# A change to a kernel

A Trainium2 kernel in raw Bass. Each change is traced through the code before it is run; then its result is given, and at the end why.

## The inputs

From the reference program:

~~~python
kernel_name = 'mk_cond_seq_d2_seqx_r4_d7d582'
~~~

The reference program's inputs, by name, type and shape:

~~~text
x: float32 [2, 1024, 256]
cond_1024: float32 [2, 256]
L0_cond_W_mod: float32 [256, 1536]
L0_cond_b_mod: float32 [1536]
L0_cond_W_qkv: float32 [256, 3072]
L0_cond_W_out: float32 [1024, 256]
L0_cond_b_out: float32 [256]
L0_cond_W1: float32 [256, 1024]
L0_cond_b1: float32 [1024]
L0_cond_W2: float32 [1024, 256]
L0_cond_b2: float32 [256]
L1_cond_norm_g: float32 [256]
L1_cond_norm_b: float32 [256]
L1_cond_Wq: float32 [256, 256]
L1_cond_bq: float32 [256]
L1_cond_Wk: float32 [256, 256]
L1_cond_bk: float32 [256]
L1_cond_Wv: float32 [256, 256]
L1_cond_bv: float32 [256]
L1_cond_emb_W: float32 [256, 512]
L1_cond_emb_b: float32 [512]
L1_cond_sn_g: float32 [256]
L1_cond_sn_b: float32 [256]
L1_cond_out_W: float32 [256, 256]
L1_cond_out_b: float32 [256]
~~~

## The kernel

This version passes the check below. Parts that the changes do not touch are left out, as marked.

~~~python
from contextlib import ExitStack
import concourse.bass as bass
from concourse import mybir
F32 = mybir.dt.float32
F32R = mybir.dt.float32r
ACT = mybir.ActivationFunctionType
ALU = mybir.AluOpType
AX = mybir.AxisListType
P = 128
B, T, D = 2, 1024, 256
KD = D // P
TT = T // P
CH = 512
NC = T // CH
TPC = CH // P
HEADS, DH = 16, 64
PAIRS = HEADS // 2
MLP = 1024
MB = MLP // P
# ... lines 20 to 22 left out
STEPS = NC * TT
# ... lines 24 to 28 left out
DMA_CREDIT = 16
RING_PRO = 6 + 2 + 16
# ... lines 31 to 36 stand in the diff
    2: [("max", 1, 3), ("proj", 0)],
    3: [("max", 1, 4), ("proj", 1)],
# ... lines 39 to 51 left out
BESIDE_W2 = [("proj", k) for k in (0, 1, 4, 2, 3, 5)] + [("vt", 0), ("vt", 1)]
# ... lines 53 to 69 left out
def wait_alone(eng, sem, value, tick):
    eng.wait_ge(sem, value)
    eng.sem_inc(tick, 1)
def ln_seq(b, k):
    if k == 0:
        return (b - 1) * 4 + 1 if b else 0
    return b * 4 + k + (1 if b < B - 1 else 0)
# ... lines 77 to 80 left out
        bank, before = self.k % 2, self.base + self.k // 2
# ... lines 82 to 89 left out
def dit_kernel(nc, x, cond, W_mod, b_mod, W_qkv, W_out, b_out, W1, b1, W2, b2,
               norm_g, norm_b, Wq, bq, Wk, bk, Wv, bv, emb_W, emb_b, sn_g, sn_b, out_W, out_b, out):
    with ExitStack() as ctx:
        place = [(nc.sbuf_base + 31) // 32 * 32]
        def at(name, shape, dt, offset):
            return nc.alloc_sbuf_tensor_at(name, shape, dt, offset=offset)
# ... lines 96 to 102 left out
        def sem(name):
            return ctx.enter_context(nc.semaphore(name))
# ... lines 105 to 110 left out
        b1c = sb("b1c", [P, MB])
# ... lines 112 to 120 left out
        xs = sb("xs", [P, TT, D])
        xnh = sb("xnh", [P, KD, T], F32R)
        xn = at("xn", [P, KD, T], F32, place[0])
# ... lines 124 to 129 stand in the diff
        Wo = sb("Wo", [P, PAIRS, D])
        wraw = sb("wraw", [P, KD, 3, P])
        wh = sb("wh", [P, KD, 3, P], F32R)
        wl = sb("wl", [P, KD, 3, P], F32R)
        xh_next = at("xh_next", [P, TT, D], F32, place[0])
# ... lines 135 to 140 stand in the diff
        qvbias = at("qvbias", [P, 2 * D], F32, place[0])
        rec = sb("rec", [P, CH])
        mpart = sb("mpart", [P, 8, 2])
        mx = sb("mx", [P, 8])
        ml = sb("ml", [P, TPC, 2, 2], F32R)
        mrow = sb("mrow", [4, CH], F32R)
        pb0 = place[0]
# ... lines 148 to 172 stand in the diff
        sc = at("sc", [P, B, KD], F32, k1 + 16384 + 32)
        cols = at("cols", [P, 16], F32, k1 + 16384 + 64)
        mc = at("mc", [P, 16, B], F32, k1 + 16384 + 128)
        lnp = at("lnp", [P, 4, KD], F32, k1 + 16384 + 256)
        gb = at("gb", [P, 2, D], F32, k1 + 16384 + 512)
        scb = at("scb", [P, B, KD, P], F32, k1 + 16384 + 4096)
        ps = ctx.enter_context(nc.psum_tensor("ps", [P, 8, 512], F32))
        st = [ps[:, 0:2, :], ps[:, 2:4, :]]
        o_ps = ps[:, 4, :]
        small_ps = ps[:, 5, :]
        ring = [ps[:, 6, :], ps[:, 7, :]]
        y_ps = [ps[:, n, 0:D] for n in range(4)]
        early_ld, const_ld = sem("early_ld"), sem("const_ld")
        tick = sem("tick")
        wo_ld = sem("wo_ld")
        mask_a, mask_b, consts = sem("mask_a"), sem("mask_b"), sem("consts")
        silu_done, scb_done, msa_ps, msa_step, msa_done = (
            sem("silu_done"), sem("scb_done"), sem("msa_ps"), sem("msa_step"), sem("msa_done"))
        modps, mod_done, mod_step = sem("modps"), sem("mod_done"), sem("mod_step")
        x_ld, xn_ld = [sem("x_ld0"), sem("x_ld1")], [sem("xn_ld0"), sem("xn_ld1")]
        x_st = sem("x_st")
        stat_done, mv_done, veps_done, rstd_done, xhat_done = (
            sem("stat_done"), sem("mv_done"), sem("veps_done"), sem("rstd_done"), sem("xhat_done"))
        lnT_full, lnT_done, xnh_done, xnl_done = sem("lnT_full"), sem("lnT_done"), sem("xnh_done"), sem("xnl_done")
        w_ld, wh_done, w_done, neg_done = sem("w_ld"), sem("wh_done"), sem("w_done"), sem("neg_done")
        ring_full = [sem("ring_full0"), sem("ring_full1")]
        ring_free = [sem("ring_free0"), sem("ring_free1")]
        small_free, mT_full, sum_full = sem("small_free"), sem("mT_full"), sem("sum_full")
        lead_done, rest_done, vT_done = sem("lead_done"), sem("rest_done"), sem("vT_done")
        asm_ld = [sem("asm_ld0"), sem("asm_ld1")]
        mx_step, m_ld = sem("mx_step"), sem("m_ld")
        st_full, exp_done, pv_done, presum_done = sem("st_full"), sem("exp_done"), sem("pv_done"), sem("presum_done")
# ... lines 205 to 210 stand in the diff
        qv_full, qv_done, qsub_done, qexp_done, q_step, q_done = (
            sem("qv_full"), sem("qv_done"), sem("qsub_done"), sem("qexp_done"), sem("q_step"), sem("q_done"))
        qt_full, qt_done, ctx_full, ctx_done, ya_full, ya_done = (
            sem("qt_full"), sem("qt_done"), sem("ctx_full"), sem("ctx_done"), sem("ya_full"), sem("ya_done"))
        x_v = x.rearrange("b (t p) d -> b p t d", p=P)
        out_v = out.rearrange("b (t p) d -> b p t d", p=P)
        rows = "(k p) n -> p k n"
# ... lines 218 to 220 left out
        def _(sp):
            for h in range(2):
                sp.dma_start(xs[:, h * 4:h * 4 + 4, :], x_v[0, :, h * 4:h * 4 + 4, :]).then_inc(x_ld[h], 16)
            with nc.allow_non_contiguous_dma(reason="small vectors into columns"):
                for dst, src in ((cT[:, :, :], cond.rearrange("b (k p) -> p b k", p=P)),
                                 (cols[:, 0:12], b_mod.rearrange("(j p) -> p j", p=P)),
                                 (Wm[:, :, 0:2 * D], W_mod.rearrange(rows, p=P)[:, :, 0:2 * D])):
                    sp.dma_start(dst, src).then_inc(early_ld, 16)
            def load_w(b, p):
                g = b * PAIRS + p
                sp.wait_ge(w_done, g + 1)
                for k in range(KD):
                    sp.dma_start(wraw[:, k, :, :], wqkv_v[k, :, :, bass.ds(p * P, P)]).then_inc(w_ld, 16)
            def assemble(b, p, par, c):
                g = b * PAIRS + p
                cs = slice(c * CH, (c + 1) * CH)
                if c == 0:
                    sp.wait_ge(st_full, g * STEPS + ST_CREDIT - STEPS)
                sp.wait_ge(rest_done, g * 4 + 2 * c + 2)
                for h in range(2):
                    s = slice(h * DH, (h + 1) * DH)
                    to = ops[par][h]
                    for dst, src in ((to[0:DH, 0:2, cs], parts[s, 0:4:2, cs]),
                                     (to[DH:P, 0:2, cs], parts[s, 1:3, cs]),
                                     (to[0:DH, 2:4, cs], parts[s, 0:4:3, cs])):
                        sp.dma_start(dst.bitcast(F32), src.bitcast(F32)).then_inc(asm_ld[h], 16)
            def max_rows(b, p, par, c, used):
                sp.wait_ge(small_free, b * SMALL_B + used + 2)
# ... lines 249 to 253 left out
            with nc.allow_non_contiguous_dma(reason="small vectors into columns"):
                for dst, src in [(Wm[:, :, 2 * D:6 * D], W_mod.rearrange(rows, p=P)[:, :, 2 * D:6 * D]),
# ... lines 256 to 265 left out
                    sp.dma_start(dst, src).then_inc(const_ld, 16)
# ... lines 267 to 272 left out
            sp.dma_start(Wo[:, :, :], W_out.rearrange(rows, p=P)).then_inc(wo_ld, 16)
            for b in range(B):
# ... lines 275 to 286 left out
                for_pairs(sp, pair)
                sp.wait_ge(st_full, (b + 1) * PAIRS * STEPS + ST_CREDIT)
                sp.dma_start(W1s[:, :, :], W1.rearrange(rows, p=P)).then_inc(w1_ld, 16)
                if b < B - 1:
                    for h in range(2):
                        sp.wait_ge(sum_full, ((b + 1) * PAIRS - 1) * 2 + h + 1 + SUM_CREDIT)
                        sp.dma_start(x_next[:, h * 4:h * 4 + 4, :], x_v[b + 1, :, h * 4:h * 4 + 4, :]).then_inc(xn_ld[h], 16)
                sp.dma_start(W2s[:, :, :], W2.rearrange(rows, p=P)).then_inc(w2_ld, 16)
                sp.wait_ge(norm_done, (b + 1) * PAIRS * 2 + 1)
# ... lines 296 to 307 stand in the diff
                for h in range(2):
                    sp.wait_ge(resid_done, b * 24 + 16 + 4 * (h + 1))
                    sp.dma_start(out_v[b, :, h * 4:h * 4 + 4, :], xs[:, h * 4:h * 4 + 4, :]).then_inc(x_st, 16)
                sp.wait_ge(x_st, (b + 1) * 32)
                if b < B - 1:
                    for h in range(2):
                        sp.dma_start(xs[:, h * 4:h * 4 + 4, :], x_v[b + 1, :, h * 4:h * 4 + 4, :]).then_inc(x_ld[h], 16)
        @block.gpsimd
        def _(pool):
            g_ = nc.gpsimd
            g_.memset(ident[:, :], 0.0).then_inc(mask_a, 1)
            g_.memset(blockdiag[:, :], 1.0).then_inc(mask_a, 1)
            g_.memset(ones[:, :], 1.0).then_inc(mask_a, 1)
            g_.memset(nhalf[:, :], -0.5).then_inc(mask_a, 1)
            pool.wait_ge(mask_a, 4)
            g_.affine_select(out=ident[:, :], in_=ident[:, :], compare_op=ALU.not_equal, fill=1.0, base=0,
                             pattern=[[-1, P]], channel_multiplier=1).then_inc(mask_b, 1)
            bd = blockdiag[:, :].rearrange("p (c l) -> p c l", l=DH1)
            g_.affine_select(out=bd, in_=bd, compare_op=ALU.is_ge, fill=0.0, base=0,
                             pattern=[[-DH1, P // DH1], [0, DH1]], channel_multiplier=1).then_inc(mask_b, 1)
            pool.wait_ge(mask_b, 2)
            g_.affine_select(out=bd, in_=bd, compare_op=ALU.is_ge, fill=0.0, base=DH1 - 1,
                             pattern=[[DH1, P // DH1], [0, DH1]], channel_multiplier=-1).then_inc(consts, 1)
            def minus_ones(par, before):
# ... lines 332 to 339 stand in the diff
                    g_.tensor_scalar(veps[:, hs], mv[:, hs, 1], EPS, 1.0, ALU.add, ALU.mult).then_inc(veps_done, 1)
                    pool.wait_ge(veps_done, n + 1)
                    g_.tensor_tensor(rstd[:, hs], veps[:, hs], nhalf[:, :], ALU.pow).then_inc(rstd_done, 1)
            def split_w(b, p):
                g = b * PAIRS + p
                pool.wait_ge(w_ld, 32 * (g + 1))
                wait_alone(pool, vT_done, 2 * g + 1, tick)
                g_.tensor_copy(wh[:, :, :, :], wraw[:, :, :, :]).then_inc(wh_done, 1)
                pool.wait_ge(wh_done, g + 1)
                g_.tensor_tensor(wl[:, :, :, :], wraw[:, :, :, :], wh[:, :, :, :].bitcast(F32),
                                 ALU.subtract).then_inc(w_done, 1)
# ... lines 351 to 355 left out
            for b in range(B):
                def pair(p, par):
                    if not (isinstance(p, int) and p in (0, PAIRS - 1)):
                        split_w(b, p + 1)
                    elif p == PAIRS - 1 and b < B - 1:
                        split_w(b + 1, 0)
                    g = b * PAIRS + p
                    for s in range(STEPS):
                        c, t = divmod(s, TT)
                        if t == 0:
                            pool.wait_ge(sum_full, g * 2 + c - 1 + SUM_CREDIT)
                            continue
                        n = (g * 2 + c) * (TT - 1) + t
# ... lines 369 to 387 stand in the diff
            for s, n in ((exp_done, EXP_CREDIT), (pv_done, PV_CREDIT), (st_full, ST_CREDIT),
                         (presum_done, PRESUM_CREDIT), (sum_full, SUM_CREDIT), (asm_ld[0], DMA_CREDIT), (asm_ld[1], DMA_CREDIT),
                         (m_ld, DMA_CREDIT), (ring_free[0], 1), (ring_free[1], 1),
                         (small_free, 1), (mT_full, 1), (o_free, 1), (norm_done, 1), (y_free, 4),
                         (w_done, 1), (vT_done, 1), (qv_done, 4), (ya_done, 2)):
                dve.sem_inc(s, n)
            def first_modulation():
                dve.wait_ge(msa_ps, 1)
                for b in range(B):
                    v.tensor_tensor(mc[:, 0:4, b], ps[:, 0, 0:8].rearrange("p (j b) -> p j b", b=B)[:, :, b],
# ... lines 398 to 437 left out
            def scale_rows(b, k, h, src):
# ... lines 439 to 441 left out
                dve.wait_ge(rstd_done, n + 1)
# ... lines 443 to 446 left out
            def residual(b, j0, gate, t):
                j = b * 24 + j0 + t
                dve.wait_ge(y_full, j + 1)
                if j0 + t >= 2:
                    dve.wait_ge(resid_done, j - 1)
                v.tensor_tensor(rtmp[:, t % 2, :], y_ps[t % 4], rowbias[:, gate, :], ALU.add).then_inc(y_free, 1)
# ... lines 453 to 457 left out
            def normalise(b, p, c, used):
                g2 = (b * PAIRS + p) * 2 + c
                dve.wait_ge(sum_full, g2 + 1 + SUM_CREDIT)
                dve.wait_ge(norm_done, g2 + 1)
# ... lines 462 to 464 left out
                v.tensor_tensor(OT[:, bass.ds(p, 1), c * CH:(c + 1) * CH].rearrange("p o n -> p (o n)"), o_raw[:, :], rec[:, :],
                                ALU.mult).then_inc(norm_done, 1)
            def side(b, p, item, r):
                if item[0] == "proj":
                    k = item[1]
                    bank, before = r.take()
                    if k < 4:
                        dst, lead = (ql, qh) if k % 2 == 0 else (kl, kh)
                        cs = slice((k // 2) * CH, (k // 2 + 1) * CH)
                        dve.wait_ge(lead_done, (b * PAIRS + p) * 4 + k + 1)
                        v.tensor_tensor(dst[:, cs], ring[bank], lead[:, cs].bitcast(F32),
                                        ALU.subtract).then_inc(ring_free[bank], 1)
# ... lines 477 to 480 left out
                elif item[0] == "max":
# ... lines 482 to 488 left out
                    if item[2] == 7:
# ... lines 490 to 498 left out
                        v.tensor_tensor(ml[:, :, :, 1], mx_v, ml[:, :, :, 0].bitcast(F32),
                                        ALU.subtract).then_inc(mx_step, 1)
            def norm_rest(b, h):
                for k in range(KD):
                    dve.wait_ge(lnT_done, (ln_seq(b, 0) * 2 + h) * 2 + k + 1)
# ... lines 504 to 509 stand in the diff
            for h in range(2):
                scale_rows(0, 0, h, xs)
# ... lines 512 to 522 left out
            for b in range(B):
                next_ring = Ring((b + 1) * (RING_B // 2))
                def beside(*wanted):
                    for item in wanted:
                        if b < B - 1:
                            side(b + 1, 0, item, next_ring)
                def pair(p, par):
                    r = Ring(b * (RING_B // 2) + RING_PRO // 2 + p * (RING_IT // 2))
                    for s in range(STEPS):
                        for of_next, *item in side_items(p, s):
                            if item[0] == "sum":
                                if item[1] == 1:
                                    normalise(b, p - 1, 1, small_use(p, ("sum", 1)))
                                else:
# ... lines 537 to 544 stand in the diff
                        dve.wait_ge(xn_ld[h], (b + 1) * 16)
                        statistics(b + 1, 0, h, x_next)
                        scale_rows(b + 1, 0, h, x_next)
                first_norm_of_next(0)
# ... lines 549 to 554 stand in the diff
                    dve.wait_ge(resid_done, b * 24 + 4 * h + 4)
                    statistics(b, 1, h, xs)
                    scale_rows(b, 1, h, xs)
# ... lines 558 to 566 stand in the diff
                    statistics(b, 2, h, xs)
                    scale_rows(b, 2, h, xs)
                def add_bias(t):
                    dve.wait_ge(qv_full, b * 8 + t + 1)
                    v.tensor_tensor(QV[:, t, :], ps[:, t % 4, :], qvbias[:, :], ALU.add).then_inc(qv_done, 1)
                def heads_of(h):
                    return QV[:, h * 4:h * 4 + 4, 0:D].rearrange("p t (h d) -> p t h d", d=DH1)
                def of_head(x, h):
                    return x[:, h * 4:h * 4 + 4, :].unsqueeze(3).to_broadcast([P, 4, H1, DH1])
                def less_max(h):
# ... lines 577 to 580 left out
                    v.tensor_tensor(q, q, of_head(qmx, h), ALU.subtract).then_inc(qsub_done, 1)
                def over_sum(h, before):
# ... lines 583 to 586 left out
                    v.reciprocal(qrs[:, h * 4:h * 4 + 4, :], qsum[:, h * 4:h * 4 + 4, :]).then_inc(q_step, 1)
                    dve.wait_ge(q_step, b * 6 + before + 2)
# ... lines 589 to 599 stand in the diff
                for h in range(KD):
                    n = b * 6 + h * 3
                    dve.wait_ge(kt_full, b * 2 + h + 1)
                    v.tensor_reduce(kmx[:, h:h + 1], ps[:, 2 * h:2 * h + 2, :], AX.XY, ALU.max).then_inc(kb_step, 1)
                    dve.wait_ge(kb_step, n + 1)
                    v.tensor_tensor(ktmp[:, h:h + 1], kmx[:, h:h + 1], bkc[:, h:h + 1], ALU.add).then_inc(kb_step, 1)
# ... lines 606 to 612 stand in the diff
                dve.wait_ge(krs_done, b + 1)
                for h in range(KD):
# ... lines 615 to 621 stand in the diff
                    scale_rows(b, 3, h, Y)
                    if h == 0:
                        beside(("max", 0, 6), ("max", 0, 7))
# ... lines 625 to 627 left out
        def _(act):
# ... lines 629 to 631 left out
            def layer_norm(b, k, func, halves=(0, 1)):
                for h in halves:
                    for j in range(KD):
                        n = (ln_seq(b, k) * 2 + h) * 2 + j
# ... lines 636 to 642 stand in the diff
                                     bias=affs[:, b, 1, k, j:j + 1], scale=affs[:, b, 0, k, j:j + 1]).then_inc(lnT_done, 1)
            def side(b, p, par, item, r, used):
                g = b * PAIRS + p
                if item[0] == "proj":
# ... lines 647 to 649 left out
                    cs = slice((k // 2) * CH, (k // 2 + 1) * CH)
                    if k == 0:
                        for h in range(2):
                            act.wait_ge(asm_ld[h], g * 96 + DMA_CREDIT)
                    if k < 4:
                        lead = qh if k % 2 == 0 else kh
                        a.copy(lead[:, cs], ring[bank]).then_inc(lead_done, 1)
                    else:
                        c = k - 4
                        a.copy(vT[:, c * CH:(c + 1) * CH], ring[bank]).then_inc(vT_done, 1)
                        act.wait_ge(vT_done, 2 * g + c + 1 + 1)
                        act.sem_inc(ring_free[bank], 1)
                elif item[0] == "vt":
# ... lines 663 to 667 left out
                    a.copy(vn[par][:, c * 4:c * 4 + 4, :],
                           ring[bank].rearrange("p (t n) -> p t n", n=P)).then_inc(ring_free[bank], 1)
                elif item[0] == "max":
                    r.take()
                    r.take()
                elif item[0] == "m":
                    n = g * 2 + item[1]
# ... lines 675 to 680 stand in the diff
                act.wait_ge(norm_done, g * 2 + c + 1)
                a.copy(o_raw[:, :], o_ps).then_inc(o_free, 1)
            act.wait_ge(msa_done, 4)
            layer_norm(0, 0, ACT.Identity)
# ... lines 685 to 688 left out
            for b in range(B):
                next_ring = Ring((b + 1) * (RING_B // 2))
                def beside(*wanted):
                    for item in wanted:
                        if b < B - 1:
                            side(b + 1, 0, 0, item, next_ring, 0)
                def pair(p, par):
                    r = Ring(b * (RING_B // 2) + RING_PRO // 2 + p * (RING_IT // 2))
                    g = b * PAIRS + p
                    for s in range(STEPS):
# ... lines 699 to 701 left out
                        c, t = divmod(s, TT)
# ... lines 703 to 706 left out
                        if s == 0 and not (isinstance(p, int) and p == 0):
                            take_output(b, p - 1, 1)
                        if s == TT:
                            take_output(b, p, 0)
# ... lines 711 to 729 stand in the diff
                query_exp(0)
                for h in range(KD):
                    act.wait_ge(kb_step, b * 6 + h * 3 + 3)
                    a.activation(KE[:, h, :], ps[:, 2 * h:2 * h + 2, :].rearrange("p c n -> p (c n)"), ACT.Exp,
                                 bias=knb[:, h:h + 1], accum_out=ksum[:, h:h + 1]).then_inc(ke_done, 1)
                query_exp(1)
                for h in range(KD):
                    for c in range(2):
                        act.wait_ge(kn_full, b * 4 + h * 2 + c + 1)
                        a.copy(KN[:, c * 4:c * 4 + 4, h * P:(h + 1) * P],
                               ps[:, 2 * h + c, :].rearrange("p (t n) -> p t n", n=P)).then_inc(kn_done, 1)
                for c in range(2):
                    for h in range(KD):
                        act.wait_ge(qt_full, b * 4 + c * 2 + h + 1)
                        a.copy(QT[:, h, c * CH:(c + 1) * CH], ps[:, 4 + h, :]).then_inc(qt_done, 1)
                for t in range(TT):
                    act.wait_ge(ya_full, b * 8 + t + 1)
                    a.copy(Y[:, t, :], ps[:, 2 + t % 2, 0:D]).then_inc(ya_done, 1)
# ... lines 748 to 750 left out
        def _(pe):
            mm = nc.tensor.matmul
# ... lines 753 to 766 left out
            def layer_norm(b, k, h):
                n = ln_seq(b, k) * 2 + h
                pe.wait_ge(xhat_done, n + 1)
                if n:
                    pe.wait_ge(lnT_done, 2 * n)
                rows_of = xh_next if k == 0 else xh
                for j in range(KD):
                    for t in range(4):
                        i = nc.tensor.transpose(ps[:, 4 + j, t * P:(t + 1) * P],
                                                rows_of[:, h * 4 + t, j * P:(j + 1) * P], ident[:, :])
                    i.then_inc(lnT_full, 1)
            def side(b, p, par, item, r):
                g = b * PAIRS + p
                if item[0] == "proj":
# ... lines 781 to 787 left out
                    cs = slice(c * CH, (c + 1) * CH)
# ... lines 789 to 803 left out
                elif item[0] == "max":
# ... lines 805 to 807 left out
                    if c == 0 and t == 0:
                        pe.wait_ge(asm_ld[h], (g + 1) * 96 + DMA_CREDIT)
# ... lines 810 to 823 left out
            def row_sums(b, p, c, used):
# ... lines 825 to 827 left out
                for h in range(2):
                    i = mm(small_ps[h * DH:(h + 1) * DH, :], ones[:, :], acc[:, c, h, :], start=True, stop=True)
                i.then_inc(sum_full, 1)
            def pv(b, p, par, s):
                S = (b * PAIRS + p) * STEPS + s
                c, t = divmod(s, TT)
                pe.wait_ge(exp_done, S + 1 + EXP_CREDIT)
                if t == 0:
                    pe.wait_ge(o_free, (b * PAIRS + p) * 2 + c + 1)
                for h in range(2):
# ... lines 838 to 849 stand in the diff
            modulation_columns(0, range(4)).then_inc(msa_ps, 1)
            layer_norm(0, 0, 0)
            layer_norm(0, 0, 1)
            r = Ring(0)
            for item in PROLOGUE:
# ... lines 855 to 858 left out
                if item[0] == "m":
                    pe.wait_ge(lnT_done, 4)
# ... lines 861 to 867 left out
            for b in range(B):
                next_ring = Ring((b + 1) * (RING_B // 2))
                def beside(*wanted):
                    for item in wanted:
                        if b < B - 1:
                            side(b + 1, 0, 0, item, next_ring)
                def pair(p, par):
                    g = b * PAIRS + p
                    r = Ring(b * (RING_B // 2) + RING_PRO // 2 + p * (RING_IT // 2))
                    for s in range(STEPS):
# ... lines 878 to 884 left out
                        if t == 0:
                            pe.wait_ge(m_ld, (g * 2 + c + 1) * 32 + DMA_CREDIT)
# ... lines 887 to 894 left out
                        for n, (of_next, *item) in enumerate(items + [(False, "pv")]):
# ... lines 896 to 904 left out
                            elif item == ["sum", 0]:
                                row_sums(b, p, 0, small_use(p, ("sum", 0)))
                            else:
                                if item[0] == "m":
# ... lines 909 to 923 stand in the diff
                        pe.wait_ge(o_free, (b + 1) * PAIRS * 2 + 1)
                        pe.wait_ge(small_free, (b + 1) * SMALL_B + 1)
                    if b < B - 1 and t in (3, 5):
# ... lines 927 to 935 stand in the diff
                            pe.wait_ge(y_free, b * 24 + 4 + n + 1 + 4)
# ... lines 937 to 962 stand in the diff
                    if t < 4:
# ... lines 964 to 971 stand in the diff
                        for t in range(4):
# ... lines 973 to 994 stand in the diff
                    pe.wait_ge(ke_done, b * 2 + h + 1)
                    for c in range(2):
                        for t in range(4):
# ... lines 998 to 1004 stand in the diff
                        i = mm(ps[:, h, 0:P], KN[:, t, h * P:(h + 1) * P], QV[:, t, D + h * P:D + (h + 1) * P],
                               start=(t == 0), stop=(t == TT - 1))
                    i.then_inc(ctx_full, 1)
# ... lines 1008 to 1014 stand in the diff
                        pe.wait_ge(qt_done, b * 4 + 2 * (t // 4) + 2)
                    pe.wait_ge(ya_done, b * 8 + t + 1)
                    for h in range(KD):
                        i = mm(ps[:, 2 + t % 2, h * P:(h + 1) * P], QT[:, h, t * P:(t + 1) * P], cm[:, h, :], start=True, stop=True)
                    i.then_inc(ya_full, 1)
                beside(("max", 0, 6))
                pe.wait_ge(ya_done, b * 8 + 8 + 2)
                for h in range(2):
                    layer_norm(b, 3, h)
                    if h == 0:
                        beside(("max", 0, 7))
                    pe.wait_ge(lnT_done, ln_seq(b, 3) * 4 + 2 * (h + 1))
                    if h == 1 and b < B - 1:
# ... lines 1028 to 1034 stand in the diff
        'L0_cond_W1', 'L0_cond_b1', 'L0_cond_W2', 'L0_cond_b2', 'L1_cond_norm_g', 'L1_cond_norm_b', 'L1_cond_Wq',
        'L1_cond_bq', 'L1_cond_Wk', 'L1_cond_bk', 'L1_cond_Wv', 'L1_cond_bv', 'L1_cond_emb_W', 'L1_cond_emb_b',
# ... lines 1037 to 1056 left out
~~~

## The check

Each version is built for the chip and then run in the instruction-level simulator with its race detector on. The run must end, and the outputs must be finite and agree with the reference within bounds. A version can fail by a data race, a semaphore race, a deadlock, NaN or inf, wrong values, a read of memory that it has not written, or a refusal by the build. The simulator fills memory that was never written with NaN and refuses most reads of bytes that still belong to an earlier tile.

## Change 1, to the kernel above

~~~diff
--- before.py
+++ after.py
@@ -31,6 +31,9 @@
 RING_IT = 16 + RING_PRO
 RING_B = RING_PRO + (PAIRS - 1) * RING_IT + 16
 SMALL_B = 4 * PAIRS
+OT_SPLIT = {0: 0, 1: 1, 2: 2, 3: 3, 4: 4, 5: 5, 8: 6}
+WO_SPLIT = 10
+LN1_AFTER = 5
 SIDE = {
     0: [("max", 1, 0)],
     1: [("max", 1, 1), ("max", 1, 2)],
@@ -124,6 +127,7 @@
         xnl = sb("xnl", [P, KD, T], F32R)
         OT0 = place[0]
         OT = sb("OT", [P, PAIRS, T])
+        OTl = at("OTl", [P, PAIRS, T], F32R, OT0)
         KE = at("KE", [P, KD, T], F32, OT0)
         KN = at("KN", [P, TT, D], F32, OT0 + 8192)
         QV = at("QV", [P, TT, 2 * D], F32, OT0 + 16384)
@@ -135,6 +139,7 @@
         vn = [sb(f"vn{i}", [P, TT, P]) for i in range(2)]
         vT = sb("vT", [P, T])
         x_next = at("x_next", [P, TT, D], F32, place[0])
+        W2h = at("W2h", [P, MB, D], F32R, place[0])
         acc = sb("acc", [P, NC, 2, CH])
         rtmp = at("rtmp", [P, 2, D], F32, place[0])
         o_raw = sb("o_raw", [P, CH])
@@ -148,25 +153,39 @@
         pb = sb("pb", [P, 4, 2, CH])
         xh = at("xh", [P, TT, D], F32, pb0)
         xT = at("xT", [P, KD, T], F32, pb0 + 8192)
+        xTl = at("xTl", [P, KD, T], F32R, pb0 + 8192)
+        Woh = at("Woh", [P, PAIRS, D], F32R, place[0])
+        Wol = at("Wol", [P, PAIRS, D], F32R, place[0] + 8192)
         parts = sb("parts", [P, 4, T], F32R)
         qh, ql, kh, kl = (parts[:, n, :] for n in range(4))
         k1 = place[0]
         ops = [None, None]
         for par in (1, 0):
+            k0 = place[0]
             ops[par] = [sb(f"ops{par}{h}", [P, 4, T], F32R) for h in range(2)]
         qq, kk, qm, km = ([[ops[par][h][:, n, :] for h in range(2)] for par in range(2)] for n in range(4))
         assert place[0] <= nc.sbuf_usable_end, place[0]
+        OTh = at("OTh", [P, PAIRS, T], F32R, k0)
         W1s = at("W1s", [P, KD, MLP], F32, k1)
-        Wqv = at("Wqv", [P, KD, 2 * D], F32, k1)
-        Wks = at("Wks", [P, KD, D], F32, k1 + 4096)
+        W1l = at("W1l", [P, KD, MLP], F32R, k1)
+        Wqvk = at("Wqvk", [P, KD * 3 * D], F32, k1)
+        Wqvkl = at("Wqvkl", [P, KD * 3 * D], F32R, k1)
         oW = at("oW", [P, KD, D], F32, k1 + 6144)
         W2s = at("W2s", [P, MB, D], F32, k1 + 8192)
+        W2l = at("W2l", [P, MB, D], F32R, k1 + 8192)
         cm = at("cm", [P, KD, P], F32, k1 + 8192)
         qmx = at("qmx", [P, TT, H1], F32, k1 + 8192 + 1024)
         qsum = at("qsum", [P, TT, H1], F32, k1 + 8192 + 1536)
         qrs = at("qrs", [P, TT, H1], F32, k1 + 8192 + 2048)
+        W1h = at("W1h", [P, KD, MLP], F32R, k1 + 16384)
+        Wqvkh = at("Wqvkh", [P, KD * 3 * D], F32R, k1 + 16384)
         QT = at("QT", [P, KD, T], F32, k1 + 16384)
+        xTh = at("xTh", [P, KD, T], F32R, k1 + 24576)
         Y = at("Y", [P, TT, D], F32, k1 + 24576)
+        def qv_of(w):
+            return w[:, 0:KD * 2 * D].rearrange("p (k n) -> p k n", k=KD)
+        def k_of(w):
+            return w[:, KD * 2 * D:KD * 3 * D].rearrange("p (k n) -> p k n", k=KD)
         Wm = at("Wm", [P, KD, 6 * D], F32, k1)
         We = at("We", [P, KD, 2 * D], F32, k1 + 12288)
         cT = at("cT", [P, B, KD], F32, k1 + 16384)
@@ -205,6 +224,9 @@
         o_free, norm_done = sem("o_free"), sem("norm_done")
         y_full, y_free, r_step, resid_done = sem("y_full"), sem("y_free"), sem("r_step"), sem("resid_done")
         w1_ld, w2_ld, l1_ld = sem("w1_ld"), sem("w2_ld"), sem("l1_ld")
+        woh_done, wol_done, w1h_done, w1l_done = sem("woh_done"), sem("wol_done"), sem("w1h_done"), sem("w1l_done")
+        w2h_done, w2l_done, l1h_done, l1l_done = sem("w2h_done"), sem("w2l_done"), sem("l1h_done"), sem("l1l_done")
+        oh_done, ol_done, xl_done, gl_done = sem("oh_done"), sem("ol_done"), sem("xl_done"), sem("gl_done")
         h_full, gelu_done = sem("h_full"), sem("gelu_done")
         kt_full, kb_step, ke_done, krs_done, kn_full, kn_done = (
             sem("kt_full"), sem("kb_step"), sem("ke_done"), sem("krs_done"), sem("kn_full"), sem("kn_done"))
@@ -296,12 +318,13 @@
                 sp.dma_start(qvbias[:, 0:D], bq.partition_broadcast(P)).then_inc(l1_ld, 16)
                 sp.dma_start(qvbias[:, D:2 * D], bv.partition_broadcast(P)).then_inc(l1_ld, 16)
                 sp.wait_ge(h_full, (b + 1) * NC * MB)
-                sp.dma_start(Wqv[:, :, 0:D], Wq.rearrange(rows, p=P)).then_inc(l1_ld, 16)
-                sp.dma_start(Wqv[:, :, D:2 * D], Wv.rearrange(rows, p=P)).then_inc(l1_ld, 16)
-                sp.dma_start(Wks[:, :, :], Wk.rearrange(rows, p=P)).then_inc(l1_ld, 16)
+                sp.dma_start(qv_of(Wqvk)[:, :, 0:D], Wq.rearrange(rows, p=P)).then_inc(l1_ld, 16)
+                sp.dma_start(qv_of(Wqvk)[:, :, D:2 * D], Wv.rearrange(rows, p=P)).then_inc(l1_ld, 16)
+                sp.dma_start(k_of(Wqvk), Wk.rearrange(rows, p=P)).then_inc(l1_ld, 16)
                 sp.dma_start(oW[:, :, :], out_W.rearrange(rows, p=P)).then_inc(l1_ld, 16)
                 if b < B - 1:
                     load_w(b + 1, 1)
+                    sp.wait_ge(y_full, b * 24 + 16)
                     for c in range(NC):
                         assemble(b + 1, 0, 0, c)
                     max_rows(b + 1, 0, 0, 0, 0)
@@ -332,8 +355,8 @@
                 for h in range(2):
                     g_.memset(km[par][h][DH:DH + 2, :].bitcast(F32), -1.0).then_inc(neg_done, 1)
                     pool.wait_ge(neg_done, before + h + 1)
-            def layer_norm(b, k):
-                for h in range(2):
+            def layer_norm(b, k, halves=(0, 1)):
+                for h in halves:
                     n = ln_seq(b, k) * 2 + h
                     hs = slice(h * 4, h * 4 + 4)
                     pool.wait_ge(mv_done, n + 1)
@@ -369,19 +392,35 @@
                         pool.wait_ge(exp_done, g * STEPS + s + 1 + EXP_CREDIT)
                         if isinstance(p, int) and p == 0 and s == 1:
                             pool.wait_ge(w_done, g + 1 + 1 + 1)
-                            minus_ones(1, 2 * (b + 1))
+                            minus_ones(1, 2 + 4 * b)
                         if t > 1:
                             pool.wait_ge(presum_done, n - 1 + PRESUM_CREDIT)
                         other = pb[:, (s - 1) % 4, :, :] if t == 1 else acc[:, c, :, :]
                         g_.tensor_tensor(acc[:, c, :, :], other, pb[:, s % 4, :, :],
                                          ALU.add).then_inc(presum_done, 1)
                 for_pairs(pool, pair)
-                if b < B - 1:
-                    layer_norm(b + 1, 0)
-                for k in range(1, 4):
-                    layer_norm(b, k)
-                    if k == 2 and b < B - 1:
-                        split_w(b + 1, 1)
+                first = b < B - 1
+                if first:
+                    layer_norm(b + 1, 0, [0])
+                pool.wait_ge(w1h_done, b + 1)
+                g_.tensor_tensor(W1l[:, :, :], W1s[:, :, :], W1h[:, :, :].bitcast(F32), ALU.subtract).then_inc(w1l_done, 1)
+                pool.wait_ge(w1l_done, b + 1)
+                if first:
+                    layer_norm(b + 1, 0, [1])
+                layer_norm(b, 1, [0])
+                pool.wait_ge(w2h_done, b + 1)
+                g_.tensor_tensor(W2l[:, :, :], W2s[:, :, :], W2h[:, :, :].bitcast(F32), ALU.subtract).then_inc(w2l_done, 1)
+                pool.wait_ge(w2l_done, b + 1)
+                layer_norm(b, 1, [1])
+                pool.wait_ge(l1h_done, b + 1)
+                g_.tensor_tensor(Wqvkl[:, :], Wqvk[:, :], Wqvkh[:, :].bitcast(F32), ALU.subtract).then_inc(l1l_done, 1)
+                pool.wait_ge(l1l_done, b + 1)
+                layer_norm(b, 2)
+                if first:
+                    pool.wait_ge(y_full, b * 24 + 16)
+                    minus_ones(0, 4 + 4 * b)
+                    split_w(b + 1, 1)
+                layer_norm(b, 3)
         @block.vector
         def _(dve):
             v = nc.vector
@@ -504,6 +543,19 @@
                     cs = slice(h * CH, (h + 1) * CH)
                     v.tensor_tensor(xnl[:, k, cs], xn[:, k, cs], xnh[:, k, cs].bitcast(F32),
                                     ALU.subtract).then_inc(xnl_done, 1)
+            def attention_rest(b, p, cs):
+                dve.wait_ge(oh_done, b * (PAIRS + 1) + p + (2 if p == PAIRS - 1 and cs.start else 1))
+                v.tensor_tensor(OTl[:, p, cs], OT[:, p, cs], OTh[:, p, cs].bitcast(F32), ALU.subtract).then_inc(ol_done, 1)
+            def gelu_rest(b, n):
+                c, m = divmod(n, MB)
+                cs = slice(c * CH, (c + 1) * CH)
+                dve.wait_ge(gelu_done, b * 16 + n + 1)
+                v.tensor_tensor(OTl[:, m, cs], OT[:, m, cs], OTh[:, m, cs].bitcast(F32), ALU.subtract).then_inc(gl_done, 1)
+            def rows_rest(b, k, h):
+                for j in range(KD):
+                    dve.wait_ge(lnT_done, (ln_seq(b, k) * 2 + h) * 2 + j + 1)
+                    cs = slice(h * CH, (h + 1) * CH)
+                    v.tensor_tensor(xTl[:, j, cs], xT[:, j, cs], xTh[:, j, cs].bitcast(F32), ALU.subtract).then_inc(xl_done, 1)
             for h in range(2):
                 dve.wait_ge(x_ld[h], 16)
                 statistics(0, 0, h, xs)
@@ -537,8 +589,17 @@
                                     normalise(b, p, 0, small_use(p, ("sum", 0)))
                             else:
                                 side(b, p + 1 if of_next else p, item, r)
+                        if isinstance(p, int) and p == PAIRS - 1:
+                            if s in OT_SPLIT:
+                                attention_rest(b, OT_SPLIT[s], slice(0, T))
+                            if s == WO_SPLIT:
+                                dve.wait_ge(woh_done, b + 1)
+                                v.tensor_tensor(Wol[:, :, :], Wo[:, :, :], Woh[:, :, :].bitcast(F32),
+                                                ALU.subtract).then_inc(wol_done, 1)
                 for_pairs(dve, pair)
+                attention_rest(b, PAIRS - 1, slice(0, CH))
                 normalise(b, PAIRS - 1, 1, SMALL_B - 1)
+                attention_rest(b, PAIRS - 1, slice(CH, T))
                 dve.wait_ge(norm_done, (b + 1) * PAIRS * 2 + 1)
                 def first_norm_of_next(h):
                     if b < B - 1:
@@ -549,6 +610,8 @@
                 for h in range(2):
                     dve.wait_ge(x_ld[h], (b + 1) * 16)
                     for t in range(h * 4, h * 4 + 4):
+                        if t == 7:
+                            rows_rest(b, 1, 0)
                         residual(b, 0, 0, t)
                     if h == 0:
                         first_norm_of_next(1)
@@ -558,9 +621,15 @@
                 if b < B - 1:
                     for h in range(2):
                         norm_rest(b + 1, h)
+                for n in range(NC * MB):
+                    gelu_rest(b, n)
+                    if n == LN1_AFTER:
+                        rows_rest(b, 1, 1)
                 dve.wait_ge(l1_ld, 96 * b + 96)
                 for h in range(2):
                     for t in range(h * 4, h * 4 + 4):
+                        if t == 7:
+                            rows_rest(b, 2, 0)
                         residual(b, 8, 1, t)
                         beside(BESIDE_W2[t])
                     dve.wait_ge(resid_done, b * 24 + 8 + 4 * h + 4)
@@ -589,11 +658,10 @@
                     v.tensor_tensor(q, q, of_head(qrs, h), ALU.mult).then_inc(q_done, 1)
                 add_bias(0)
                 add_bias(1)
-                beside(("max", 0, 0))
                 add_bias(2)
                 add_bias(3)
+                rows_rest(b, 2, 1)
                 less_max(0)
-                beside(("max", 0, 1))
                 for t in range(4, TT):
                     add_bias(t)
                 over_sum(0, 1)
@@ -606,7 +674,7 @@
                     dve.wait_ge(kb_step, n + 2)
                     v.tensor_tensor(knb[:, h:h + 1], bkc[:, h:h + 1], ktmp[:, h:h + 1], ALU.subtract).then_inc(kb_step, 1)
                 less_max(1)
-                beside(("max", 0, 2), ("max", 0, 3), ("max", 0, 4))
+                beside(("max", 0, 0), ("max", 0, 1), ("max", 0, 2))
                 dve.wait_ge(ke_done, b * 2 + 2)
                 v.reciprocal(krs, ksum).then_inc(krs_done, 1)
                 over_sum(1, 4)
@@ -615,7 +683,7 @@
                     dve.wait_ge(ctx_full, b * 2 + h + 1)
                     v.scalar_tensor_tensor(cm[:, h, :], ps[:, h, 0:P], krs[:, h:h + 1], blockdiag[:, :],
                                            ALU.mult, ALU.mult).then_inc(ctx_done, 1)
-                beside(("max", 0, 5))
+                beside(("max", 0, 3), ("max", 0, 4), ("max", 0, 5))
                 for h in range(2):
                     dve.wait_ge(ya_done, b * 8 + 4 * h + 4 + 2)
                     statistics(b, 3, h, Y)
@@ -636,7 +704,11 @@
                         cs = slice(h * CH, (h + 1) * CH)
                         act.wait_ge(lnT_full, n + 1)
                         if k == 0:
-                            a.activation(xnh[:, j, cs], ps[:, 4 + j, :], func,
+                            lead = xnh
+                        elif k < 3:
+                            lead = xTh
+                        if k < 3:
+                            a.activation(lead[:, j, cs], ps[:, 4 + j, :], func,
                                          bias=affs[:, b, 1, k, j:j + 1], scale=affs[:, b, 0, k, j:j + 1])
                         to = xn[:, j, cs] if k == 0 else xT[:, j, cs]
                         a.activation(to, ps[:, 4 + j, :], func,
@@ -675,6 +747,10 @@
                     act.wait_ge(mT_full, n + 1 + 1)
                     act.wait_ge(m_ld, 32 * n + DMA_CREDIT)
                     a.copy(mrow[:, :], small_ps[0:4, :]).then_inc(small_free, 1)
+            def attention_lead(b, p, cs):
+                last_half = p == PAIRS - 1 and cs.stop == CH
+                act.wait_ge(norm_done, (b * PAIRS + p) * 2 + (1 if last_half else 2) + 1)
+                a.copy(OTh[:, p, cs], OT[:, p, cs]).then_inc(oh_done, 1)
             def take_output(b, p, c):
                 g = b * PAIRS + p
                 act.wait_ge(pv_done, g * STEPS + (c + 1) * TT + PV_CREDIT)
@@ -711,19 +787,40 @@
                         for of_next, *item in side_items(p, s):
                             if item[0] != "sum":
                                 side(b, p + 1 if of_next else p, 1 - par if of_next else par, item, r, 0)
+                        if isinstance(p, int) and p == PAIRS - 1:
+                            if s in OT_SPLIT:
+                                attention_lead(b, OT_SPLIT[s], slice(0, T))
+                            if s == WO_SPLIT:
+                                for h in range(2):
+                                    act.wait_ge(asm_ld[h], (b + 1) * PAIRS * 96 + DMA_CREDIT)
+                                act.wait_ge(wo_ld, 16)
+                                a.copy(Woh[:, :, :], Wo[:, :, :]).then_inc(woh_done, 1)
                 for_pairs(act, pair)
+                attention_lead(b, PAIRS - 1, slice(0, CH))
                 take_output(b, PAIRS - 1, 1)
+                attention_lead(b, PAIRS - 1, slice(CH, T))
+                act.wait_ge(w1_ld, 16 * (b + 1))
+                a.copy(W1h[:, :, :], W1s[:, :, :]).then_inc(w1h_done, 1)
                 if b < B - 1:
                     layer_norm(b + 1, 0, ACT.Identity)
-                for c in range(NC):
-                    layer_norm(b, 1, ACT.Identity, [c])
-                    for m in range(MB):
-                        n = b * 16 + c * MB + m
-                        act.wait_ge(h_full, n + 1)
-                        a.activation(OT[:, m, c * CH:(c + 1) * CH], ps[:, m % 4, :], ACT.Gelu,
-                                     bias=b1c[:, m:m + 1]).then_inc(gelu_done, 1)
-                beside(*BESIDE_W2)
-                layer_norm(b, 2, ACT.Identity)
+                act.wait_ge(w2_ld, 16 * (b + 1))
+                a.copy(W2h[:, :, :], W2s[:, :, :]).then_inc(w2h_done, 1)
+                layer_norm(b, 1, ACT.Identity, [0])
+                for n in range(NC * MB):
+                    c, m = divmod(n, MB)
+                    act.wait_ge(h_full, b * 16 + n + 1)
+                    cs = slice(c * CH, (c + 1) * CH)
+                    a.activation(OTh[:, m, cs], ps[:, m % 4, :], ACT.Gelu, bias=b1c[:, m:m + 1])
+                    a.activation(OT[:, m, cs], ps[:, m % 4, :], ACT.Gelu,
+                                 bias=b1c[:, m:m + 1]).then_inc(gelu_done, 1)
+                    if n == LN1_AFTER:
+                        layer_norm(b, 1, ACT.Identity, [1])
+                act.wait_ge(l1_ld, 96 * (b + 1))
+                a.copy(Wqvkh[:, :], Wqvk[:, :]).then_inc(l1h_done, 1)
+                beside(*BESIDE_W2[:7])
+                layer_norm(b, 2, ACT.Identity, [0])
+                beside(BESIDE_W2[7])
+                layer_norm(b, 2, ACT.Identity, [1])
                 def query_exp(h):
                     act.wait_ge(qsub_done, b * 2 + h + 1)
                     a.activation(QV[:, h * 4:h * 4 + 4, 0:D], QV[:, h * 4:h * 4 + 4, 0:D], ACT.Exp).then_inc(qexp_done, 1)
@@ -838,12 +935,17 @@
                     hs = slice(h * DH, (h + 1) * DH)
                     i = mm(o_ps[hs, :], vn[par][:, t, hs], pb[:, s % 4, h, :], start=(t == 0), stop=(t == TT - 1))
                 i.then_inc(pv_done, 1)
-            def product(b, j0, t, lhs, rhs, n):
+            def product(b, j0, t, terms, n):
                 j = b * 24 + j0 + t
                 pe.wait_ge(y_free, j + 1)
                 for k in range(n):
-                    i = mm(y_ps[t % 4], lhs[:, k, t * P:(t + 1) * P], rhs[:, k, :], start=(k == 0), stop=(k == n - 1))
+                    for lhs, rhs in terms:
+                        i = mm(y_ps[t % 4], lhs[:, k, t * P:(t + 1) * P], rhs[:, k, :],
+                               start=(k == 0 and lhs is terms[0][0] and rhs is terms[0][1]),
+                               stop=(k == n - 1 and lhs is terms[-1][0]))
                 i.then_inc(y_full, 1)
+            def of_parts(xh_, xl_, wh_, wl_):
+                return ((xh_, wh_), (xh_, wl_), (xl_, wh_))
             pe.wait_ge(consts, 1)
             pe.wait_ge(early_ld, 48)
             pe.wait_ge(silu_done, 1)
@@ -909,15 +1011,14 @@
                                     pe.wait_ge(small_free, b * SMALL_B + small_use(p, tuple(item)) + 1)
                                 side(b, p + 1 if of_next else p, 1 - par if of_next else par, item, r)
                     if isinstance(p, int) and p == 0:
-                        pe.wait_ge(neg_done, 2 * (b + 2))
+                        pe.wait_ge(neg_done, 4 + 4 * b)
                 for_pairs(pe, pair)
                 pv(b, PAIRS - 1, 1, STEPS - 1)
-                if b == 0:
-                    pe.wait_ge(wo_ld, 16)
+                pe.wait_ge(wol_done, b + 1)
                 for t in range(TT):
                     if t in (0, 4):
-                        pe.wait_ge(norm_done, (b + 1) * PAIRS * 2 + (0 if t == 0 else 1))
-                    product(b, 0, t, OT, Wo, PAIRS)
+                        pe.wait_ge(ol_done, (b + 1) * (PAIRS + 1) - (1 if t == 0 else 0))
+                    product(b, 0, t, of_parts(OTh, OTl, Woh, Wol), PAIRS)
                     if t == 0:
                         row_sums(b, PAIRS - 1, 1, SMALL_B - 1)
                     if t == 3:
@@ -927,9 +1028,9 @@
                         layer_norm(b + 1, 0, t // 5)
                     if t == 6:
                         layer_norm(b, 1, 0)
-                pe.wait_ge(w1_ld, 16 * (b + 1))
+                pe.wait_ge(w1l_done, b + 1)
                 for c in range(NC):
-                    pe.wait_ge(lnT_done, (ln_seq(b, 1) * 2 + c + 1) * 2)
+                    pe.wait_ge(xl_done, b * 8 + 2 * c + 2)
                     for m in range(MB):
                         n = c * MB + m
                         if n < 4:
@@ -937,26 +1038,30 @@
                         else:
                             pe.wait_ge(gelu_done, b * 16 + n - 3)
                         for k in range(KD):
-                            i = mm(ps[:, m % 4, :], W1s[:, k, m * P:(m + 1) * P], xT[:, k, c * CH:(c + 1) * CH],
-                                   start=(k == 0), stop=(k == KD - 1))
+                            for x, w in of_parts(xTh, xTl, W1h, W1l):
+                                i = mm(ps[:, m % 4, :], w[:, k, m * P:(m + 1) * P], x[:, k, c * CH:(c + 1) * CH],
+                                       start=(k == 0 and w is W1h and x is xTh), stop=(k == KD - 1 and x is xTl))
                         i.then_inc(h_full, 1)
-                        if n == 5:
+                        if n == LN1_AFTER:
                             layer_norm(b, 1, 1)
-                pe.wait_ge(w2_ld, 16 * (b + 1))
+                pe.wait_ge(w2l_done, b + 1)
                 if b < B - 1:
                     pe.wait_ge(xnl_done, (b + 1) * 4 + 4)
                 for t in range(TT):
                     if t < 4:
                         pe.wait_ge(gelu_done, b * 16 + 12 + t + 1)
-                    product(b, 8, t, OT, W2s, MB)
+                    if t % TPC == 0:
+                        pe.wait_ge(gl_done, b * 16 + 8 + 8 * (t // TPC))
+                    product(b, 8, t, of_parts(OTh, OTl, W2h, W2l), MB)
                     beside(BESIDE_W2[t])
                     if t == 6:
                         layer_norm(b, 2, 0)
                 def keys(c):
                     for h in range(KD):
                         for k in range(KD):
-                            i = mm(ps[:, 2 * h + c, :], Wks[:, k, h * P:(h + 1) * P], xT[:, k, c * CH:(c + 1) * CH],
-                                   start=(k == 0), stop=(k == KD - 1))
+                            for x, w in of_parts(xTh, xTl, Wqvkh, Wqvkl):
+                                i = mm(ps[:, 2 * h + c, :], k_of(w)[:, k, h * P:(h + 1) * P], x[:, k, c * CH:(c + 1) * CH],
+                                       start=(k == 0 and w is Wqvkh and x is xTh), stop=(k == KD - 1 and x is xTl))
                         if c == NC - 1:
                             i.then_inc(kt_full, 1)
                 def queries_values(t):
@@ -964,8 +1069,9 @@
                         pe.wait_ge(y_free, b * 24 + 12 + t + 1 + 4)
                     pe.wait_ge(qv_done, b * 8 + t + 1)
                     for k in range(KD):
-                        i = mm(ps[:, t % 4, :], xT[:, k, t * P:(t + 1) * P], Wqv[:, k, :],
-                               start=(k == 0), stop=(k == KD - 1))
+                        for x, w in of_parts(xTh, xTl, Wqvkh, Wqvkl):
+                            i = mm(ps[:, t % 4, :], x[:, k, t * P:(t + 1) * P], qv_of(w)[:, k, :],
+                                   start=(k == 0 and w is Wqvkh and x is xTh), stop=(k == KD - 1 and x is xTl))
                     i.then_inc(qv_full, 1)
                 def queries_transposed(c):
                     for h in range(KD):
@@ -973,22 +1079,20 @@
                             n = c * 4 + t
                             i = nc.tensor.transpose(ps[:, 4 + h, t * P:(t + 1) * P], QV[:, n, h * P:(h + 1) * P], ident[:, :])
                         i.then_inc(qt_full, 1)
-                pe.wait_ge(lnT_done, ln_seq(b, 2) * 4 + 2)
-                pe.wait_ge(l1_ld, 96 * (b + 1))
+                pe.wait_ge(xl_done, b * 8 + 4 + 2)
+                pe.wait_ge(l1l_done, b + 1)
                 queries_values(0)
                 queries_values(1)
-                beside(("max", 0, 0))
                 queries_values(2)
                 queries_values(3)
                 layer_norm(b, 2, 1)
-                beside(("max", 0, 1))
-                pe.wait_ge(lnT_done, ln_seq(b, 2) * 4 + 4)
+                pe.wait_ge(xl_done, b * 8 + 4 + 4)
                 for t in range(4, TT):
                     queries_values(t)
                 pe.wait_ge(qv_done, b * 8 + 8 + 4)
                 keys(0)
                 keys(1)
-                beside(("max", 0, 2))
+                beside(("max", 0, 0))
                 pe.wait_ge(q_done, b * 2 + 1)
                 queries_transposed(0)
                 for h in range(KD):
@@ -998,7 +1102,7 @@
                             n = c * 4 + t
                             i = nc.tensor.transpose(ps[:, 2 * h + c, t * P:(t + 1) * P], KE[:, h, n * P:(n + 1) * P], ident[:, :])
                         i.then_inc(kn_full, 1)
-                beside(("max", 0, 3), ("max", 0, 4))
+                beside(("max", 0, 1), ("max", 0, 2))
                 for h in range(KD):
                     pe.wait_ge(kn_done, b * 4 + 2 * h + 2)
                     for t in range(TT):
@@ -1008,7 +1112,7 @@
                 pe.wait_ge(q_done, b * 2 + 2)
                 pe.wait_ge(qt_done, b * 4 + 2)
                 queries_transposed(1)
-                beside(("max", 0, 5))
+                beside(("max", 0, 3), ("max", 0, 4), ("max", 0, 5))
                 pe.wait_ge(ctx_done, b * 2 + 2)
                 for t in range(TT):
                     if t % 4 == 0:
@@ -1028,7 +1132,9 @@
                         pe.wait_ge(small_free, (b + 1) * SMALL_B + 1)
                         beside(("m", 0))
                     for t in range(h * 4, h * 4 + 4):
-                        product(b, 16, t, xT, oW, KD)
+                        product(b, 16, t, ((xT, oW),), KD)
+                if b < B - 1:
+                    pe.wait_ge(neg_done, 6 + 4 * b)
                 pe.wait_ge(y_free, (b + 1) * 24 + 4 - 2)
 N_CONST_DMAS = 16
 _INS = ['x', 'cond_1024', 'L0_cond_W_mod', 'L0_cond_b_mod', 'L0_cond_W_qkv', 'L0_cond_W_out', 'L0_cond_b_out',
~~~

### Trace

1. The hunks in order.
- Constants `OT_SPLIT`, `WO_SPLIT`, `LN1_AFTER`.
- `OTl` (F32R) aliases `OT`. `W2h` sits at the start of `acc`. `xTl` aliases `xT`. `Woh`, `Wol` sit on `parts`.
- `k0` ends the loop as the start of `ops[0]`, and `OTh` sits there. `W1l`, `Wqvk`, `Wqvkl`, `W2l` lie in the first 16 KiB of `k1`; `W1h`, `Wqvkh` at +16384; `xTh` at +24576.
- Twelve new semaphores.
- SP: loads go to `Wqvk`; a wait on `y_full` precedes `assemble`.
- Pool: halves in `layer_norm`, three low-part subtractions, new `minus_ones` counts.
- DVE: `attention_rest`, `gelu_rest`, `rows_rest`, the `Wol` subtraction, moved max items.
- ACT: lead copies into `OTh`, `Woh`, `W1h`, `W2h`, `Wqvkh`, `xTh`; a doubled Gelu.
- PE: three-term products, new waits, moved max items.

2. Layout in bytes per partition. Each `ops` tensor is 4·1024·4 = 16384. `ops[1]` covers k1..k1+32768 and `ops[0]` covers k0..k0+32768. `OTh` is 8·1024·4 = 32768 and fills `ops[0]` exactly. `Woh` plus `Wol` is 16384, the size of `parts`. `W2h` is 8192, the `c = 0` half of `acc`, and it overlaps `rtmp` only if `rtmp` starts there: `rtmp` is placed after `acc`, on `o_raw`, so it does not. `Wqvk` is 6144 bytes and ends where `oW` starts. All additions use `at`, so no space is added. `x_next` (8192) has the same offset as `W2h`, both being placed at `place[0]` just before `acc`. This needs a check.

3. Does `W2h` overwrite `x_next` while DVE reads it? ACT runs `layer_norm(b + 1, 0, ACT.Identity)` before the copy. Its last `lnT_full` wait follows PE's `xhat_done` wait for half 1, which follows `scale_rows(b + 1, 0, 1, x_next)`, so the reads are over. For b = 1 there is no `x_next`. There `acc[:, 0]` was last read by the row sums of chunk 0, behind `norm_done` ≥ 16b+16, and `attention_lead(b, 7, slice(0, CH))` waits for (8b+7)·2+1+1, that same value. Ordered for both batches.

4. `OTh` over `ops[0]` during pair 7 (par 1). Pair 6 read `ops[0]` in its score matmuls. ACT at pair 7, s = 0, has passed the exp of pair 6's last step, and that needed those matmuls complete. The lead waits on `norm_done` give 3, 5, …, 13 for p = 0..5, 15 for p = 6, then 16 and 17; with the credit of 1, `normalise` of g2 raises the count to g2+2, so pair 6 chunk 1 (g2 = 13) gives 15. These match. `oh_done` counts 9 per batch; the DVE waits are 1..7, 8, 9, and PE waits for `ol_done` 8 at t = 0 and 9 at t = 4. At t = 0 only columns below 512 are read. `row_sums` for chunk 1 follows t = 0, so no cycle forms with the second half of pair 7.

5. In-place `OTl`: ACT's read of `OT` is complete at `oh_done` before DVE rewrites it. `Woh` over `parts`: ACT waits for `asm_ld` at (b+1)·768+16, all assembly reads of pair 7. `Wo` is not overwritten, since `Wol` lies on `parts`, so batch 1 reads it intact.

6. `W1h` at k1+16384 covers `ops[1][1]`. The copy follows `w1_ld`, whose DMA followed `st_full` at the end of the batch, so the scores are done. `xTh` likewise. Pool order: ln(b+1,0,[0]), `w1h_done`, ln [1], ln(b,1,[0]), `w2h_done`, ln(b,1,[1]). The `mv_done` order of `ln_seq` is kept. `w2h_done` needs ACT's ln(b+1,0), which needs only earlier pool work. No cycle appears.

7. DVE against PE in the MLP. `rows_rest(b, 1, 0)` at t = 7 needs PE's `layer_norm(b, 1, 0)` after product 6, which needs `y_free` from residual 2 and `xhat_done` from DVE after h = 0; both come earlier. `residual` 7 follows. PE n < 8 waits `xl_done` 8b+2, which is met. At n = 5 PE transposes half 1, needing DVE's `scale_rows(b, 1, 1)`, issued before the `gelu_rest` loop. ACT then runs its half 1, DVE runs `rows_rest(b, 1, 1)`, and PE at c = 1 waits for 8b+4. The counts of 2 per call, 8 per batch, agree.

8. The doubled Gelu: only the second activation carries `gelu_done`, and DVE reads `OTh` from the first. The same shape occurs for `lead` in `layer_norm`. The Trainium skill (PSUM — Partial Sum Buffer) states that the ScalarE queue is strict FIFO and that engine-attached increments fire on completion, so the first write precedes the increment. Gelu writes to `OT` and `OTh` follow `h_full`, which follows all eight `Wo` products on PE. DVE's earlier `OTl` writes were waited on by PE through `ol_done`.

9. `Wqvk` loads overwrite `W1l` after `h_full` reaches 16(b+1), so PE's reads are done, and pool's write preceded them via `w1l_done`. `Wqvkh` over `W1h` follows `l1_ld` at 96(b+1), the full count. Pool: `l1h_done`, subtraction, then ln(b,2). PE's `W2` products need `gl_done` 8 and 16, from DVE before its `l1_ld` wait. `beside` items on ACT come after the `Wqvkh` copy, which depends only on SP. SP's `load_w(b + 1, 1)` waits `w_done` already met by `split_w(b + 1, 0)`. The proj items write `qh`, `ql` over `Woh`, `Wol` after PE's later matmuls, hence after the `Wo` products.

10. `xTh` rewrite for k = 2 follows PE's transposes at t = 6, after all `W1` matmuls. `xT` rewrite by ACT against DVE's `rows_rest(b, 1, ·)` is ordered through PE's `xl_done` wait. `cm`, `qmx` on `W2l` follow `qv_full`, after the `W2` products. `QV` over `OTl` likewise. `QT` over `Wqvkh` follows `qt_full`, issued after `keys(1)`. `Y` over `xTh` follows `ya_full`. For k = 3, `xT` is written whole and the last product uses fp32.

11. `assemble(b + 1, 0, 0, c)` writes `ops[0]` after `y_full` ≥ 24b+16, all `OTh` reads. DVE's `OTh` reads are chained by `gl_done`. Pool's `minus_ones(0, 4 + 4 * b)` sets `km[0][h][DH:DH + 2]` under the same wait. Does it collide with the assembly DMAs? They write `to[0:DH, 0:2]`, `to[DH:P, 0:2]` and `to[0:DH, 2:4]`; `km` is slot 3 at partitions 64..65, which is disjoint. `neg_done`: 2 from the prologue, 4 after pair 0, 6 after the new call, 8 in batch 1; PE waits 4, 6, 8. Partitions 64 upward of slots 2 and 3 now hold `OTh` data apart from those rows; the matmul lines that read `qm`, `km` are left out. `ops[1]` already is overwritten in the MLP phase in the printed code, which is consistent with reads limited to restored rows, but this stays unconfirmed.

12. Could SP's new wait deadlock? `y_full` 24b+16 comes from product t = 7, which precedes every moved max item; the beside items before it are proj and vt only. The ring order ("max" 0..7) is the same on PE and DVE. PE's ("max",0,0) follows `keys(1)`; DVE's follows `less_max(1)`, and `q_done` for half 0 is issued earlier. PE's max 1 and 2 come after `ke_done`, which needs only `kb_step`. DVE's `krs` and `over_sum(1, 4)` follow max 2, and PE waits `q_done` 2b+2 after issuing it. ACT's `query_exp(1)` needs `less_max(1)`, earlier. `ctx_done` precedes DVE's max 3..5. No cycle found.

13. Flags. In `product`, start holds for the first term only; stop holds for the `xl` term, and for the single-term call at k = n−1. F32R moving widths are 256 and 512. Producers write F32R through ACT, DVE or pool. DMAs land in F32 names on the same bytes; the builder's view of that is not printed.

14. No fault follows from the printed lines. The riskiest access is `OTh` over `ops[0]`, closed by `sp.wait_ge(y_full, b * 24 + 16)` and the pool wait of the same value. A race hidden in omitted lines remains possible. The forecast is a pass.

Verdict before the run: it passes the check (chance of passing: 66 in 100).

### Result

The version failed with a data race.

~~~text
RaceCondition: Serialization hazard (Pool instruction with Q7 core 4 writing SBUF partitions 64-79 then Pool instruction with Q7 core 0 writing SBUF partitions 64-79): the earlier instruction is Pool instruction #165 and engine Pool is only synchronized with Pool instructions through #164 when the current instruction issues; two Q7 cores both reading, or both writing, the same 16 SBUF partitions at the same time can corrupt data and hang the Pool engine (seen on trn2 hardware). Make the Pool engine wait for the earlier instruction's completion before it issues the current one.
Earlier instruction:
I-926 :  PL TensorTensor wait:S[veps_done]>=8 out=[dt.float32@rstd_62_set+4:[[8, 128], [1, 4]]] in=[dt.float32@veps_61_set+4:[[8, 128], [1, 4]], dt.float32@nhalf_57_set:[[4, 128], [1, 4]]] op=AluOpType.pow  update:S[rstd_done]++1
Current instruction:
I-928 :  PL Memset wait:S[y_full]>=16 out=[dt.float32@ops00_100_set+265216:[[4096, 2], [1, 1024]]] mode=Const constant=3212836864  update:S[neg_done]++1
~~~

## Trying a fix

The message pairs two Pool instructions. I-926, #165, is the `ALU.pow` that writes `rstd` on 128 partitions; its `veps_done>=8` is n + 1 with n = 7, so it is `layer_norm(0, 2)`, half 1 (`ln_seq(0, 2)` is 3). I-928 is the first memset of `minus_ones(0, 4 + 4 * b)`, with b = 0. Cores are counted from the operand's start partition: `km[0][0][DH:DH + 2, :]` starts at 64, so core 0 writes there, while core 4 may still write `rstd` on 64-79. The `y_full` wait concerns PE's products; the `veps_done` wait synchronizes only #164. The change placed the memset right behind this pow. Pool needs a wait on that pow's own `rstd_done`, n + 1 = 2·`ln_seq(b, 2)` + 2. Here it serves the one faulty call; in `minus_ones` it would burden others. `minus_ones(1, 2 + 4 * b)` already has the `w_done` wait, and both memsets end behind `neg_done`.

~~~diff
--- before.py
+++ after.py
@@ -419,4 +419,5 @@
                 if first:
                     pool.wait_ge(y_full, b * 24 + 16)
+                    pool.wait_ge(rstd_done, ln_seq(b, 2) * 2 + 2)
                     minus_ones(0, 4 + 4 * b)
                     split_w(b + 1, 1)
~~~

For b = 0 the wait is `rstd_done` ≥ 8, reached when pow #165 completes, so core 0 cannot start the memset beside core 4. The pow is already issued and needs nothing later, so no deadlock arises, and the printed credits give `rstd_done` none. No space or increment changes. The remaining risk is a fault that the early stop hid, such as a read of `ops[0]` rows left holding `OTh`, or an ordering in batch 1. Chance of passing: 73 in 100.

The patched version passed the check.

The run confirms that the reported pair is now ordered and that no further fault showed in this check; the patched version was not run on a chip. The patch cures the fault: Pool waits for the completion of its own `pow` before the memset. It gives up only the overlap of those two instructions, keeps the whole change, and the printed code shows no other place to mend. The `w_done` wait that the try names is not enough by itself for `minus_ones(1, 2 + 4 * b)`: in batch 1 it asks for 11, which `split_w(1, 1)` reaches before Pool issues the `pow` of `layer_norm(0, 3)`. There the `exp_done` wait gives the order, since PE comes to the scores of batch 1 only after `layer_norm(0, 3, 1)`, whose `xhat_done` wait lies behind DVE's wait on `rstd_done`; the lines of the scores and exponentials are left out, so that last link is inferred.

## Why change 1 failed

The message gives the rule that decides the case, and disjoint tensors do not lift it. The Trainium skill (GPSIMD Engine Reference) says consecutive Pool instructions are no barrier between cores. In the passing kernel `minus_ones(1, …)` stood behind waits on `exp_done` and `w_done`. On trn2 such overlap has been seen to corrupt data and hang the engine; whether the cores meet depends on timing.

The trace in hindsight. Step 11 went wrong. It asked of the memset only "Does it collide with the assembly DMAs?", found the bytes disjoint and counted `neg_done`. It never looked at the Pool instruction just before. Step 14's "No fault follows from the printed lines" is false for the same reason: "the pool wait of the same value" does close `OTh` over `ops[0]`, but `y_full` ≥ 24b+16 says nothing about the completion of Pool's own `pow`.

The printed code showed the gap. Pool's `layer_norm` ends on `.then_inc(rstd_done, 1)` with no Pool wait on that count after it, and the memset starts at partition 64 rather than 0.

Step 2 misjudged a size: `acc` is 2·2·512·4 = 8192 bytes per partition, so `W2h` covers all of it and not only the `c = 0` half, and step 3 checked only `acc[:, 0]`. The order still holds, because ACT's `attention_lead(b, PAIRS - 1, slice(CH, T))` before the copy waits for `norm_done` 16b+17, which follows the row sums of chunk 1. Step 9 puts `qh` and `ql` over both `Woh` and `Wol`; by the offsets these two lie over `Woh`, and `kh` and `kl` lie over `Wol`. The order it gives holds for all four. The counts in steps 4 and 11 hold.

To carry over. When a change adds or moves a Pool instruction, compare the start partitions of its operands with those of the Pool instructions around it that may run beside it. Where two different cores would both read or both write the same 16 partitions, check that Pool waits for the completion of the earlier instruction before it issues the later one, even where the tensors are disjoint. A wait on another engine's semaphore counts only if that increment follows the earlier Pool instruction's completion.
